# Attention phase: evacuation of the two value-product PSUM banks and the joining of even and odd head strips, redistributed over ScalarE, GpSimd and VectorE

A Trainium2 kernel in raw Bass, reviewed for correctness before it was run.

## The reference

~~~python
import numpy as np
import jax
import jax.numpy as jnp
def _softmax(x, axis=-1):
    return jax.nn.softmax(x, axis=axis)
def _gelu(x):
    return jax.nn.gelu(x, approximate=True)
def _silu(x):
    return jax.nn.silu(x)
def _sigmoid(x):
    return jax.nn.sigmoid(x)
def _layernorm(x, axis=-1, eps=1e-05):
    m = jnp.mean(x, axis=axis, keepdims=True)
    v = jnp.var(x, axis=axis, keepdims=True)
    return (x - m) / jnp.sqrt(v + eps)
def _scatter_add(tgt, idx, src, axis=0):
    return tgt.at[idx].add(src)
def _segment_sum(src, seg, n):
    return jax.ops.segment_sum(src, seg, n)
kernel_name = 'mk_audio_tower_d1_tok_audfeat1024_r4_4cb25a'
def setup_inputs(seed: int=0):
    np.random.seed(seed)
    _w = jnp.asarray
    def _rec_inputs():
        import jax
        import jax.numpy as jnp
        _rk = jax.random.key(seed)
        x = -0.000125008 + 0.999885 * jax.random.normal(jax.random.fold_in(_rk, 1), (32, 375, 256), jnp.float32)
        return x
    x = _rec_inputs()
    def _L0_tok_setup():
        import jax, jax.numpy as jnp
        import numpy as np
        H = 32
        DECAY = 0.9
        key = jax.random.key(seed)
        ks = jax.random.split(key, 6)
        B, T, D = (8, 1024, 256)
        x = jax.random.normal(ks[0], (B, T, D), dtype=jnp.float32)
        s = 1.0 / np.sqrt(D)
        Wv = jax.random.normal(ks[1], (D, D), dtype=jnp.float32) * s
        bv = jax.random.normal(ks[2], (D,), dtype=jnp.float32) * s
        Wo = jax.random.normal(ks[3], (D, D), dtype=jnp.float32) * s
        bo = jax.random.normal(ks[4], (D,), dtype=jnp.float32) * s
        w = jnp.asarray(DECAY ** np.arange(H), dtype=jnp.float32)
        decay_w = w / jnp.sum(w)
        return {'x': x, 'Wv': Wv, 'bv': bv, 'Wo': Wo, 'bo': bo, 'decay_w': decay_w}
    _L0_tok_all = _L0_tok_setup()
    _L0_tok_in = {k: v for k, v in _L0_tok_all.items() if k in ('Wv', 'bv', 'Wo', 'bo', 'decay_w')}
    del _L0_tok_all
    def _L0_attn_setup():
        import jax, jax.numpy as jnp
        import numpy as np
        D_MODEL = 256
        N_HEADS = 16
        HEAD_DIM = D_MODEL // N_HEADS
        key = jax.random.key(seed)
        ks = jax.random.split(key, 9)
        s = 1.0 / np.sqrt(D_MODEL)
        inp = {'x': jax.random.normal(ks[0], (4, 512, D_MODEL), dtype=jnp.float32), 'wq': jax.random.uniform(ks[1], (D_MODEL, D_MODEL), jnp.float32, -s, s), 'bq': jax.random.uniform(ks[2], (D_MODEL,), jnp.float32, -s, s), 'wk': jax.random.uniform(ks[3], (D_MODEL, D_MODEL), jnp.float32, -s, s), 'bk': jax.random.uniform(ks[4], (D_MODEL,), jnp.float32, -s, s), 'wv': jax.random.uniform(ks[5], (D_MODEL, D_MODEL), jnp.float32, -s, s), 'bv': jax.random.uniform(ks[6], (D_MODEL,), jnp.float32, -s, s), 'wo': jax.random.uniform(ks[7], (D_MODEL, D_MODEL), jnp.float32, -s, s), 'bo': jax.random.uniform(ks[8], (D_MODEL,), jnp.float32, -s, s)}
        return inp
    _L0_attn_all = _L0_attn_setup()
    _L0_attn_in = {k: v for k, v in _L0_attn_all.items() if k in ('wq', 'bq', 'wk', 'bk', 'wv', 'bv', 'wo', 'bo')}
    del _L0_attn_all
    def _L0_ffn_setup():
        import jax, jax.numpy as jnp
        import numpy as np
        HIDDEN = 256
        N_ROUTED = 16
        N_SHARED = 2
        TOP_K = 2
        MID_R = HIDDEN // 4
        MID_S = HIDDEN // 2
        key = jax.random.key(seed)
        ks = jax.random.split(key, 8)
        s = 0.02
        return {'x': jax.random.normal(ks[0], (2, 256, HIDDEN), dtype=jnp.float32), 'router_w': jax.random.normal(ks[1], (HIDDEN, N_ROUTED), dtype=jnp.float32) * s, 'wg_r': jax.random.normal(ks[2], (N_ROUTED, HIDDEN, MID_R), dtype=jnp.float32) * s, 'wu_r': jax.random.normal(ks[3], (N_ROUTED, HIDDEN, MID_R), dtype=jnp.float32) * s, 'wd_r': jax.random.normal(ks[4], (N_ROUTED, MID_R, HIDDEN), dtype=jnp.float32) * s, 'wg_s': jax.random.normal(ks[5], (N_SHARED, HIDDEN, MID_S), dtype=jnp.float32) * s, 'wu_s': jax.random.normal(ks[6], (N_SHARED, HIDDEN, MID_S), dtype=jnp.float32) * s, 'wd_s': jax.random.normal(ks[7], (N_SHARED, MID_S, HIDDEN), dtype=jnp.float32) * s}
    _L0_ffn_all = _L0_ffn_setup()
    _L0_ffn_in = {k: v for k, v in _L0_ffn_all.items() if k in ('router_w', 'wg_r', 'wu_r', 'wd_r', 'wg_s', 'wu_s', 'wd_s')}
    del _L0_ffn_all
    return {'x': x, 'L0_tok_Wv': _L0_tok_in['Wv'], 'L0_tok_bv': _L0_tok_in['bv'], 'L0_tok_Wo': _L0_tok_in['Wo'], 'L0_tok_bo': _L0_tok_in['bo'], 'L0_tok_decay_w': _L0_tok_in['decay_w'], 'L0_attn_wq': _L0_attn_in['wq'], 'L0_attn_bq': _L0_attn_in['bq'], 'L0_attn_wk': _L0_attn_in['wk'], 'L0_attn_bk': _L0_attn_in['bk'], 'L0_attn_wv': _L0_attn_in['wv'], 'L0_attn_bv': _L0_attn_in['bv'], 'L0_attn_wo': _L0_attn_in['wo'], 'L0_attn_bo': _L0_attn_in['bo'], 'L0_ffn_router_w': _L0_ffn_in['router_w'], 'L0_ffn_wg_r': _L0_ffn_in['wg_r'], 'L0_ffn_wu_r': _L0_ffn_in['wu_r'], 'L0_ffn_wd_r': _L0_ffn_in['wd_r'], 'L0_ffn_wg_s': _L0_ffn_in['wg_s'], 'L0_ffn_wu_s': _L0_ffn_in['wu_s'], 'L0_ffn_wd_s': _L0_ffn_in['wd_s']}
def reference(x, L0_tok_Wv, L0_tok_bv, L0_tok_Wo, L0_tok_bo, L0_tok_decay_w, L0_attn_wq, L0_attn_bq, L0_attn_wk, L0_attn_bk, L0_attn_wv, L0_attn_bv, L0_attn_wo, L0_attn_bo, L0_ffn_router_w, L0_ffn_wg_r, L0_ffn_wu_r, L0_ffn_wd_r, L0_ffn_wg_s, L0_ffn_wu_s, L0_ffn_wd_s):
    import jax
    import jax.numpy as jnp
    def _L0_tok_ref(x, Wv, bv, Wo, bo, decay_w):
        import jax, jax.numpy as jnp
        import numpy as np
        H = 32
        DECAY = 0.9
        B, T, D = x.shape
        Hlen = decay_w.shape[0]
        x_pad = jnp.pad(x, ((0, 0), (Hlen, 0), (0, 0)))
        kernel = jnp.broadcast_to(decay_w[:, None, None], (Hlen, 1, D))
        s = jax.lax.conv_general_dilated(x_pad, kernel, window_strides=(1,), padding='VALID', dimension_numbers=('NWC', 'WIO', 'NWC'), feature_group_count=D)
        attended = s @ Wv.T + bv * jnp.sum(decay_w)
        return attended @ Wo.T + bo
    def _L0_attn_ref(x, wq, bq, wk, bk, wv, bv, wo, bo):
        import jax, jax.numpy as jnp
        import numpy as np
        D_MODEL = 256
        N_HEADS = 16
        HEAD_DIM = D_MODEL // N_HEADS
        b, s, d = x.shape
        h, hd = (N_HEADS, HEAD_DIM)
        q = (x @ wq + bq).reshape(b, s, h, hd).transpose(0, 2, 1, 3)
        k = (x @ wk + bk).reshape(b, s, h, hd).transpose(0, 2, 1, 3)
        v = (x @ wv + bv).reshape(b, s, h, hd).transpose(0, 2, 1, 3)
        scores = jnp.einsum('bhqd,bhkd->bhqk', q, k) / jnp.sqrt(jnp.float32(hd))
        causal = jnp.tril(jnp.ones((s, s), dtype=bool))
        scores = jnp.where(causal, scores, -jnp.inf)
        weights = jax.nn.softmax(scores, axis=-1)
        attn = jnp.einsum('bhqk,bhkd->bhqd', weights, v)
        attn = attn.transpose(0, 2, 1, 3).reshape(b, s, d)
        return attn @ wo + bo
    def _L0_ffn_ref(x, router_w, wg_r, wu_r, wd_r, wg_s, wu_s, wd_s):
        import jax, jax.numpy as jnp
        import numpy as np
        HIDDEN = 256
        N_ROUTED = 16
        N_SHARED = 2
        TOP_K = 2
        MID_R = HIDDEN // 4
        MID_S = HIDDEN // 2
        orig_shape = x.shape
        flat = x.reshape(-1, orig_shape[-1])
        gs = jnp.einsum('td,ndm->tnm', flat, wg_s)
        us = jnp.einsum('td,ndm->tnm', flat, wu_s)
        out = jnp.einsum('tnm,nmd->td', jax.nn.silu(gs) * us, wd_s)
        logits = (flat @ router_w).astype(jnp.float32)
        probs = jax.nn.softmax(logits, axis=-1)
        weights, indices = jax.lax.top_k(probs, TOP_K)
        weights = weights / (weights.sum(axis=-1, keepdims=True) + 1e-09)
        weights = weights.astype(x.dtype)
        comb = jnp.sum(jax.nn.one_hot(indices, N_ROUTED, dtype=x.dtype) * weights[..., None], axis=1)
        g = jnp.einsum('td,edm->tem', flat, wg_r)
        u = jnp.einsum('td,edm->tem', flat, wu_r)
        h = jax.nn.silu(g) * u
        h = h * comb[:, :, None]
        out = out + jnp.einsum('tem,emd->td', h, wd_r)
        return out.reshape(orig_shape)
    h = _L0_tok_ref(x, L0_tok_Wv, L0_tok_bv, L0_tok_Wo, L0_tok_bo, L0_tok_decay_w)
    h = h + _L0_attn_ref(_layernorm(h, axis=-1), L0_attn_wq, L0_attn_bq, L0_attn_wk, L0_attn_bk, L0_attn_wv, L0_attn_bv, L0_attn_wo, L0_attn_bo)
    h = h + _L0_ffn_ref(_layernorm(h, axis=-1), L0_ffn_router_w, L0_ffn_wg_r, L0_ffn_wu_r, L0_ffn_wd_r, L0_ffn_wg_s, L0_ffn_wu_s, L0_ffn_wd_s)
    return h
_drawn_inputs = setup_inputs
def setup_inputs(seed=0):
    import zlib
    import numpy as np
    out = dict(_drawn_inputs(seed))
    spreads = {}
    factors = {'L0_attn_bq': 8.0,
     'L0_attn_bk': 8.0,
     'L0_ffn_router_w': 3.248,
     'L0_ffn_wg_r': 3.172,
     'L0_ffn_wu_r': 2.985,
     'L0_ffn_wd_r': 2.993}
    for name, (base, spread) in spreads.items():
        noise = np.random.default_rng([zlib.crc32(name.encode()), seed]).standard_normal(out[name].shape)
        drawn = base * np.exp(spread * noise) if base else spread * noise
        out[name] = jnp.asarray(drawn.astype(out[name].dtype))
    for name, factor in factors.items():
        out[name] = (out[name] * factor).astype(out[name].dtype)
    return out
~~~

## The kernel before

This version passed the check below.

Parts that the change does not touch are left out, as marked.

~~~python
from contextlib import ExitStack
import concourse.bass as bass
from concourse import mybir
F32 = mybir.dt.float32
F32R = mybir.dt.float32r
BF16 = mybir.dt.bfloat16
U32 = mybir.dt.uint32
ALU = mybir.AluOpType
ACT = mybir.ActivationFunctionType
AX = mybir.AxisListType
P = 128
BANK = 512
EPS = 1e-5
MASKED = -3.0e38
class Shapes:
    def __init__(self, x, decay_w, wg_r, wg_s):
        self.B, self.S_in, self.D = x.shape
        self.TAPS = decay_w.shape[0]
        self.S = self.S_in + 1
        self.KC = self.D // P
        self.H = 16
        self.HD = self.D // self.H
# ... lines 23 to 34 left out
class ExpertWeights:
    def __init__(self, sh, sb, sem, router_w, wg_r, wu_r, wd_r, wg_s, wu_s, wd_s):
        self.sh = sh
        C = sh.RC + sh.NS
# ... lines 39 to 45 left out
    def load(self, eng, name):
# ... lines 47 to 50 left out
        if name in ("gate", "up"):
            raw_, routed, common = (self.gate, wg_r, wg_s) if name == "gate" else (self.up, wu_r, wu_s)
            for k in range(2):
                for e2 in range(2):
                    one(raw_[:, k, 0:RC, sh.MR * e2:sh.MR * (e2 + 1)],
                        routed.rearrange("(c e) (k p) m -> e k p c m", e=2, k=2)[e2, k])
                one(raw_[:, k, RC:C, :], common.rearrange("n (k p) m -> k p n m", k=2)[k])
        elif name == "down":
            one(self.down[:, 0:RC, :], wd_r.rearrange("(c e) m d -> (e m) c d", e=2))
            one(self.down[:, RC:C, :], wd_s.rearrange("n m d -> m n d"))
        else:
            one(self.router[:, :, :], router_w.rearrange("(k p) e -> p k e", k=2))
def attention_phase(nc, sem, sh, front, experts, h2_dram, x, tok_Wv, tok_bv, tok_Wo, tok_bo, decay_w,
                    wq, bq, wk, bk, wv, bv, wo, bo):
    S, D, NT, T, B = sh.S, sh.D, sh.NT, sh.T, sh.B
    BAND = P + sh.TAPS
    GROUPS, UNITS = 4, 7
    CUT = [S - P * t for t in range(NT)]
    OFF = [0, CUT[0], CUT[0] + CUT[1]]
    PW = sum(CUT)
    ROWS = 3 * sh.HD
    with ExitStack() as ctx:
        def sb(name, shape, dt=F32):
            return ctx.enter_context(nc.sbuf_tensor(name, shape, dt))
        bank = [ctx.enter_context(nc.psum_tensor(f"bank{i}", [P, BANK], F32)) for i in range(8)]
        bank_max, bank_exp = bank[0:2], bank[2:4]
        bank_pv = bank[4:6]
        bank_dense = bank[6:8]
        ident = sb("ident", [P, P])
        ident_bf = sb("ident_bf", [P, P], BF16)
        causal = sb("causal", [P, 4, P], BF16)
        band = sb("band", [P, BAND])
        strip_half = sb("strip_half", [P, 2])
        minus_half = sb("minus_half", [P, NT])
        w_mix = [sb(f"w_mix_{s}", [P, 2, D], F32R) for s in ("hi", "lo")]
# ... lines 86 to 98 left out
        out_rows = [sb(f"out_rows{p}", [P, NT, D]) for p in range(2)]
        normed = sb("normed", [P, NT, D])
        stats = sb("stats", [P, NT, 6])
        moments = sb("moments", [P, NT, 2])
        var_eps = sb("var_eps", [P, NT])
        rstd = sb("rstd", [P, NT])
        q_rows = [sb(f"q_rows{p}", [P, 8, S], F32R) for p in range(2)]
        k_rows = [sb(f"k_rows{p}", [P, 8, S], F32R) for p in range(2)]
        val = [sb(f"val{p}", [P, NT, 8, 64]) for p in range(2)]
        neg_max = sb("neg_max", [P, NT, 2, 8])
        maxT = [sb(f"maxT_{s}", [8, 2, S], F32R) for s in ("hi", "lo")]
        probs = [sb(f"probs{p}", [P, 4, PW]) for p in range(2)]
        even_attn = sb("even_attn", [P, S])
        even_sum = sb("even_sum", [P, S])
        attn_raw = sb("attn_raw", [P, S])
        sums_swapped = sb("sums_swapped", [P, S])
        sums = sb("sums", [P, S])
        recip = sb("recip", [P, S])
        attnT = sb("attnT", [P, 2, S])
        passed_dve, passed_pool, passed_sp = (sem(f"passed_{e}") for e in ("dve", "pool", "sp"))
        x_loaded = [sem(f"x_loaded{p}") for p in range(2)]
        rows_loaded = [[sem(f"rows_loaded{p}_{h}") for h in range(2)] for p in range(2)]
        max_loaded = [[sem(f"max_loaded{p}_{h}") for h in range(2)] for p in range(2)]
        stored = [sem(f"stored{p}") for p in range(2)]
        dense_done = sem("dense_done")
        dense_hi = sem("dense_hi")
        dense_read = sem("dense_read")
        moments_done = sem("moments_done")
        s_stats = sem("s_stats")
        var_done = sem("var_done")
        rstd_done = sem("rstd_done")
        normed_done = sem("normed_done")
        resid_done = sem("resid_done")
        max_scores = sem("max_scores")
        max_taken = sem("max_taken")
        exp_scores = sem("exp_scores")
        exp_done = sem("exp_done")
        probs_masked = sem("probs_masked")
        pv_done = sem("pv_done")
        even_kept = sem("even_kept")
        pv_read = sem("pv_read")
        sums_ready = sem("sums_ready")
        recip_done = sem("recip_done")
        attn_done = sem("attn_done")
        flat0 = probs[0][:, :, :].rearrange("p a b -> p (a b)")
        flat1 = probs[1][:, :, :].rearrange("p a b -> p (a b)")
        raw = {n: flat0[:, 512 * i:512 * (i + 1)].rearrange("p (k d) -> p k d", k=2)
               for i, n in enumerate(("wq", "wk", "wv", "tv", "to"))}
        perm = {n: flat1[:, 512 * i:512 * (i + 1)].rearrange("p (k d) -> p k d", k=2)
                for i, n in enumerate(("wq", "wk"))}
        toT = flat1[:, 1024:1536].rearrange("p (k d) -> p k d", k=2)
        bvb = flat1[:, 2048:2304].rearrange("p (k m) -> p k m", k=2)
        row = flat1[0:1, 2304:2304 + P + BAND]
# ... lines 152 to 159 left out
        taps_dram = nc.dram_tensor("taps_row", [1, P + BAND], F32, kind="Internal").ap()
# ... lines 161 to 164 left out
        with nc.Block() as block:
# ... lines 166 to 180 left out
            MIX_LOADS, QKV_LOADS, LATE_LOADS = 16 * 6, 16 * 5, 16 * 3
# ... lines 182 to 297 left out
        FIRST, LAST = -3, B
        LOOP_FROM, LOOPS = 1, (B - 6) // 2
        DENSE = 16
# ... lines 301 to 346 left out
        MAX_UNITS = [(0, (0, 1, 2, 3)), (1, (0, 1)), (1, (2, 3)), (2, (0,)), (2, (1,)), (2, (2,)), (2, (3,))]
        EXP_UNITS = [(0, (0,)), (0, (1,)), (0, (2,)), (0, (3,)), (1, (0, 1)), (1, (2, 3)), (2, (0, 1, 2, 3))]
        KEYS_OF = [P, 2 * P, S]
        with nc.Block() as block:
            @block.tensor
            def _(eng):
# ... lines 353 to 413 left out
                def out_rows_(st, n):
                    if n == 0:
                        eng.wait_ge(attn_done, st.at(-1, 2, 2))
                    ps = open_bank(st, f"out{n}")
                    for m, t in enumerate([(0, 1), (2,)][n]):
# ... lines 419 to 422 left out
                    close(last)
                def max_T(st, half, shift):
                    ps = open_bank(st, f"maxT{half}")
                    eng.wait_ge(max_taken, st.at(shift, GROUPS * UNITS, 2 * UNITS * (half + 1)))
                    for t in range(NT):
                        last = eng.transpose(ps[0:8, t * P:t * P + T[t]], neg_max[0:T[t], t, half, :],
                                             ident[0:T[t], 0:T[t]])
                    close(last)
                def scores_for_max(st, g, u):
                    n = g * UNITS + u
                    par = n % 2
                    if u == 0 and g % 2 == 0:
                        eng.wait_ge(rows_loaded[(st.b + 1) % 2][g // 2], st.turn(1, 192, 192))
                    if not (st.b + 1 == 0 and isinstance(st.i, int) and n < 2):
                        eng.wait_ge(max_taken, st.at(1, GROUPS * UNITS, n - 1))
                    ps = bank_max[par]
                    t, heads = MAX_UNITS[u]
# ... lines 440 to 452 left out
                def scores_for_exp(st, g, u):
                    n = g * UNITS + u
                    par = n % 2
                    if u == 0 and g % 2 == 0:
                        eng.wait_ge(max_loaded[st.b % 2][g // 2], st.turn(0, 64, 64))
                    if not (st.b == 0 and isinstance(st.i, int) and n < 2):
                        eng.wait_ge(exp_done, st.at(0, GROUPS * UNITS, n - 1))
                    ps = bank_exp[par]
                    t, heads = EXP_UNITS[u]
# ... lines 462 to 465 left out
                        slot = 4 * (g // 2) + j
                        last = eng.matmul(ps[0:T[t], m * w:(m + 1) * w],
                                          k[64 * c:64 * c + 64, slot, t * P:t * P + T[t]],
                                          q[64 * c:64 * c + 64, slot, t * P:S],
                                          start=(m == 0), stop=(m == len(heads) - 1), skip_group_check=True)
                    last.then_inc(exp_scores, 1)
                def products_with_values(st, g, shift, t):
                    par = (st.b + shift) % 2
                    e = g % 2
                    if g == 0 and t == 0:
                        eng.wait_ge(dense_read, st.read_before("val1"))
                    if t == 0 and not (st.b == 0 and isinstance(st.i, int) and g < 2):
                        eng.wait_ge(pv_read if e else even_kept, st.at(shift, 2, g // 2))
                    eng.wait_ge(probs_masked, st.at(shift, GROUPS * NT, g * NT + t + 1))
                    kk = T[t]
                    for j in range(4):
                        last = eng.matmul(bank_pv[e][32 * j:32 * j + 32, t * P:S],
                                          val[par][0:kk, t, 4 * (g // 2) + j, 32 * e:32 * e + 32],
                                          probs[g % 2][0:kk, j, OFF[t]:OFF[t] + CUT[t]],
                                          start=(t == 0), stop=(t == NT - 1),
                                          tile_position=(0, 32 * j), skip_group_check=True)
                    if t == NT - 1:
                        last.then_inc(pv_done, 1)
                def step(st):
                    for n in range(GROUPS * UNITS):
                        g, u = divmod(n, UNITS)
                        if st.maxima:
                            scores_for_max(st, g, u)
                        if st.attend:
                            scores_for_exp(st, g, u)
                        if st.front and n in (1, 2):
                            hid_rows(st, n - 1)
                        if n == 3 and st.attend:
                            max_T(st, 1, 0)
                        if 2 <= u < 2 + NT:
                            if g == 0 and st.finish:
                                products_with_values(st, 3, -1, u - 2)
                            if g > 0 and st.attend:
                                products_with_values(st, g - 1, 0, u - 2)
                        if st.maxima and n in (5, 26):
                            values(st, (5, 26).index(n))
                        if st.front and n in (7, 8):
                            normed_T(st, n - 7)
# ... lines 509 to 512 left out
                        if n == 16 and st.maxima:
                            max_T(st, 0, 1)
                        if st.finish and n in (18, 19):
                            out_rows_(st, n - 18)
                        if st.mix and n in (23, 24):
                            conv(st, n - 23)
                run_steps(eng, step)
            @block.scalar
            def _(eng):
                def take_hi(st, name, dst, rows=P, bias=None):
                    par, k = st.product(name)
                    eng.wait_ge(dense_done, k + 1)
                    src = bank_dense[par][0:rows, 0:S]
                    if bias is None:
                        ins = eng.activation(dst, src, ACT.Copy)
                    else:
                        ins = eng.activation(dst, src, ACT.Identity, bias=bias)
                    ins.then_inc(dense_hi, 1)
                def keep_even(st, half):
                    if not (isinstance(st.i, int) and st.b == 0 and half == 0):
                        eng.wait_ge(pv_read, st.at(0, 2, half))
                    eng.wait_ge(pv_done, st.at(0, GROUPS, 2 * half + 1))
                    eng.activation(even_attn[:, :], bank_pv[0][:, 0:S], ACT.Copy, scale=strip_half[:, 0:1])
                    eng.activation(even_sum[:, :], bank_pv[0][:, 0:S], ACT.Copy, scale=strip_half[:, 1:2])\
                        .then_inc(even_kept, 1)
                def exps(st, g, u):
                    n = g * UNITS + u
                    if u == 0 and not (isinstance(st.i, int) and st.b == 0 and g < 2):
                        eng.wait_ge(pv_done, st.at(0, GROUPS, g - 1))
                    eng.wait_ge(exp_scores, st.at(0, GROUPS * UNITS, n + 1))
                    t, heads = EXP_UNITS[u]
                    w = CUT[t]
                    first = heads[0]
                    eng.activation(probs[g % 2][0:T[t], first:first + len(heads), OFF[t]:OFF[t] + w],
                                   bank_exp[n % 2][0:T[t], 0:len(heads) * w].rearrange("k (m w) -> k m w", w=w),
                                   ACT.Exp).then_inc(exp_done, 1)
                def step(st):
                    for n in range(GROUPS * UNITS):
                        g, u = divmod(n, UNITS)
                        if st.attend:
                            exps(st, g, u)
                        if n == 3 and st.attend:
                            take_hi(st, "maxT1", maxT[0][0:8, 1, :], 8)
                        if st.front and n in (7, 8):
                            take_hi(st, f"nT{n - 7}", nT[st.b % 2][0][:, n - 7, :])
                        if n in (12, 26) and st.attend:
                            keep_even(st, n // 14)
                        if st.front and n in (10, 11):
                            if n == 10:
                                if not (isinstance(st.i, int) and st.b == -2):
                                    for h in range(2):
                                        eng.wait_ge(rows_loaded[(st.b + 1) % 2][h], st.turn(1, 192, 192))
                            take_hi(st, f"q{n - 10}", q_flat[0][:, n - 10, :], bias=bias_q[:, n - 10:n - 9])
                        if st.front and n in (12, 13):
                            take_hi(st, f"k{n - 12}", k_flat[0][:, n - 12, :], bias=bias_k[:, n - 12:n - 11])
                        if n == 16 and st.maxima:
                            take_hi(st, "maxT0", maxT[0][0:8, 0, :], 8)
                        if st.mix and n in (23, 24):
                            take_hi(st, f"conv{n - 23}", mixed[0][:, n - 23, :])
                run_steps(eng, step)
            @block.vector
            def _(eng):
                HALF_1_AT, HALF_0_AT = (5, 10, 12, 13, 14, 15), (19, 21, 22, 23, 26, 27)
                HI = ["maxT1", "nT0", "nT1", "q0", "q1", "k0", "k1", "maxT0", "conv0", "conv1"]
                def take_lo(st, name, dst, hi, rows=P, bias=None):
                    par, k = st.product(name)
                    eng.wait_ge(dense_hi, st.hi_at + [m for m in HI if m in st.dense].index(name) + 1)
                    src = bank_dense[par][0:rows, 0:S]
                    if bias is None:
                        ins = eng.tensor_tensor(dst, src, hi.bitcast(F32), ALU.subtract)
                    else:
                        ins = eng.scalar_tensor_tensor(out=dst, in0=src, scalar=bias, in1=hi.bitcast(F32),
                                                       op0=ALU.add, op1=ALU.subtract)
                    ins.then_inc(dense_read, 1)
                def maxima(st, g, u):
                    n = g * UNITS + u
                    eng.wait_ge(max_scores, st.at(1, GROUPS * UNITS, n + 1))
                    t, heads = MAX_UNITS[u]
                    hf, e = g // 2, g % 2
# ... lines 592 to 596 left out
                def hid_out(st, n):
                    par, k = st.product(f"hid{n}")
                    if n == 0 and not (isinstance(st.i, int) and st.b < 0):
                        eng.wait_ge(resid_done, st.at(0, NT, NT))
                    eng.wait_ge(dense_done, k + 1)
                    for m, t in enumerate([(0, 1), (2,)][n]):
                        last = eng.tensor_tensor(hid[st.b % 2][0:T[t], t, :], bank_dense[par][0:T[t], m * D:(m + 1) * D],
                                                 bias_mix[0:T[t], :], ALU.add)
                    last.then_inc(dense_read, 1)
                def norm_stats(st):
# ... lines 607 to 610 left out
                    for t in range(NT):
                        wait_alone(eng, s_stats, st.at(2, NT, t + 1), passed_dve)
                        eng.bn_aggr(moments[0:T[t], t, :], stats[0:T[t], t, :]).then_inc(moments_done, 1)
                def norm(st):
                    eng.wait_ge(rstd_done, st.at(2, 1, 1))
                    for t in range(NT):
                        eng.tensor_scalar(normed[0:T[t], t, :], hid[st.b % 2][0:T[t], t, :],
                                          moments[0:T[t], t, 0:1], rstd[0:T[t], t:t + 1],
                                          ALU.subtract, ALU.mult).then_inc(normed_done, 1)
                def values(st, n):
                    par, k = st.product(f"val{n}")
                    eng.wait_ge(dense_done, k + 1)
                    for m, t in enumerate([(0, 1), (2,)][n]):
                        dst = val[(st.b + 1) % 2][0:T[t], t, :, :].rearrange("k a (q f) -> k a q f", q=4)[:, :, 0::3, :]
                        src = bank_dense[par][0:T[t], m * D:(m + 1) * D].rearrange("k (a e f) -> k a e f", e=2, f=16)
                        b = bias_v[0:T[t], :].rearrange("k (a e f) -> k a e f", e=2, f=16)
                        last = eng.tensor_tensor(dst, src, b, ALU.add)
                    last.then_inc(dense_read, 1)
                def out_sum(st, n):
                    if n == 0:
                        eng.wait_ge(resid_done, st.at(-1, NT, NT))
                        if not (isinstance(st.i, int) and st.b - 1 < 2):
                            eng.wait_ge(stored[(st.b - 1) % 2], st.turn(-3, 32, 32))
                    par, k = st.product(f"out{n}")
                    eng.wait_ge(dense_done, k + 1)
                    for m, t in enumerate([(0, 1), (2,)][n]):
                        last = eng.tensor_tensor(out_rows[(st.b - 1) % 2][0:T[t], t, :],
                                          bank_dense[par][0:T[t], m * D:(m + 1) * D],
                                          resid[(st.b - 1) % 2][0:T[t], t, :], ALU.add)
                    last.then_inc(dense_read, 1)
                def gather_sums(st, half, shift, piece):
                    if piece == 0:
                        eng.wait_ge(even_kept, st.at(shift, 2, half + 1))
                        eng.wait_ge(pv_done, st.at(shift, GROUPS, 2 * half + 2))
                        if not (isinstance(st.i, int) and st.b + shift == 0 and half == 0):
                            eng.wait_ge(attn_done, st.at(shift, 2, half))
                        eng.scalar_tensor_tensor(out=attn_raw[:, :], in0=bank_pv[1][:, 0:S], scalar=strip_half[:, 1:2],
                                                 in1=even_attn[:, :], op0=ALU.mult, op1=ALU.add)
                        eng.scalar_tensor_tensor(out=sums_swapped[:, :], in0=bank_pv[1][:, 0:S],
                                                 scalar=strip_half[:, 0:1], in1=even_sum[:, :],
                                                 op0=ALU.mult, op1=ALU.add).then_inc(pv_read, 1)
                    elif piece == 1:
                        wait_alone(eng, pv_read, st.at(shift, 2, half + 1), passed_dve)
                        eng.stream_shuffle(sums[:, :], sums_swapped[:, :], [(i + 16) % 32 for i in range(32)])\
                            .then_inc(sums_ready, 1)
                    else:
                        if piece == 2:
                            eng.wait_ge(sums_ready, st.at(shift, 2, half + 1))
                        cols = slice((piece - 2) * (S // 4), (piece - 1) * (S // 4))
                        eng.reciprocal(recip[:, cols], sums[:, cols]).then_inc(recip_done, 1)
                def step(st):
                    for n in range(GROUPS * UNITS):
                        g, u = divmod(n, UNITS)
                        if st.maxima:
                            maxima(st, g, u)
                        if st.front and n in (2, 3):
                            hid_out(st, n - 2)
                            if n == 3:
                                norm_stats(st)
                        if n == 4 and st.attend:
                            take_lo(st, "maxT1", maxT[1][0:8, 1, :], maxT[0][0:8, 1, :], 8)
                        if n == 5 and st.front:
                            norm(st)
                        if st.finish and n in HALF_1_AT:
                            gather_sums(st, 1, -1, HALF_1_AT.index(n))
                        if st.maxima and n in (6, 27):
                            values(st, (6, 27).index(n))
                        if st.front and n in (8, 9):
                            j = n - 8
# ... lines 680 to 686 left out
                        if n == 17 and st.maxima:
                            take_lo(st, "maxT0", maxT[1][0:8, 0, :], maxT[0][0:8, 0, :], 8)
                        if st.attend and n in HALF_0_AT:
                            gather_sums(st, 0, 0, HALF_0_AT.index(n))
                        if st.finish and n in (19, 20):
                            out_sum(st, n - 19)
                        if st.mix and n in (24, 25):
# ... lines 694 to 696 left out
                FULL_HI = len(HI)
# ... lines 698 to 703 left out
            def _(eng):
                def mask(st, g, t):
                    last_unit = (4, 6, 7)[t]
                    wait_alone(eng, exp_done, st.at(0, GROUPS * UNITS, g * UNITS + last_unit), passed_pool)
                    d = T[t]
                    blk = probs[g % 2][0:d, :, OFF[t]:OFF[t] + d]
                    eng.affine_select(out=blk, in_=blk, compare_op=ALU.is_ge, fill=0.0, base=0,
                                      pattern=[[0, 4], [1, d]], channel_multiplier=-1).then_inc(probs_masked, 1)
                def norm_scale(st):
                    wait_alone(eng, moments_done, st.at(2, NT, NT), passed_pool)
                    eng.tensor_scalar(var_eps[:, :], moments[:, :, 1], EPS, None, ALU.add).then_inc(var_done, 1)
                    eng.wait_ge(var_done, st.at(2, 1, 1))
                    eng.tensor_tensor(rstd[:, :], var_eps[:, :], minus_half[:, :], ALU.pow).then_inc(rstd_done, 1)
                def normalise(st, half, shift):
                    if shift == 0:
                        if st.finish:
                            _, k = st.product("out1")
                            eng.wait_ge(dense_read, k + 1)
                    elif 0 <= st.real - 2:
                        eng.wait_ge(dense_read, st.read_before("out1"))
                    eng.wait_ge(recip_done, st.at(shift, 8, 4 * half + 4))
                    eng.tensor_tensor(attnT[:, half, :], attn_raw[:, :], recip[:, :], ALU.mult).then_inc(attn_done, 1)
                def residual(st):
                    par = (st.b + 1) % 2
                    eng.wait_ge(dense_read, st.read_before("hid1"))
                    if st.finish:
                        _, k = st.product("out1")
                        eng.wait_ge(dense_read, k + 1)
                    for t in range(NT):
                        eng.tensor_tensor(resid[par][0:T[t], t, :], hid[par][0:T[t], t, :],
                                          bias_o[0:T[t], :], ALU.add).then_inc(resid_done, 1)
                def step(st):
                    if st.front:
                        norm_scale(st)
                    for g in range(GROUPS):
                        if st.attend:
                            for t in range(NT):
                                mask(st, g, t)
                        if g == 1 and st.finish:
                            normalise(st, 1, -1)
                        if g == 2 and st.maxima:
                            residual(st)
                    if st.attend:
                        normalise(st, 0, 0)
                run_steps(eng, step)
            @block.sync
            def _(eng):
                def load_x(st):
                    for shift in (3, 4, 5) if st.b == FIRST else (5,):
                        if isinstance(st.i, int) and st.b + shift + 2 * st.i >= B:
                            continue
                        par = (st.b + shift) % 2
                        if shift == 5:
# ... lines 757 to 762 left out
                        eng.dma_start(x_in[par][0:sh.T_in[-1], NT - 1, :], x[n, full:, :])\
                            .then_inc(x_loaded[par], 16)
                def rows(st, half):
                    par = st.b % 2
                    if half == 0:
                        _, k = st.product("k1")
                        wait_alone(eng, dense_read, k + 1, passed_sp)
                    if st.attend:
                        eng.wait_ge(exp_done, st.at(0, GROUPS * UNITS, 2 * UNITS * (half + 1)))
                    for flat, dst, order in ((q_flat, q_rows, (0, 0, 1)), (k_flat, k_rows, (0, 1, 0))):
                        for c in range(2):
                            for n, part in enumerate(order):
                                eng.dma_start(dst[par][64 * c + 16 * n:64 * c + 16 * n + 16, 4 * half:4 * half + 4, :]
                                              .bitcast(F32),
                                              flat[part][64 * half:64 * half + 64, c, :].bitcast(F32)
                                              ).then_inc(rows_loaded[par][half], 16)
                def max_rows(st, half, shift):
                    par = (st.b + shift) % 2
                    _, k = st.product(f"maxT{half}")
                    eng.wait_ge(dense_read, k + 1)
                    for c in range(2):
                        for part in range(2):
                            row_ = 64 * c + ROWS + part
                            eng.dma_start(q_rows[par][row_:row_ + 1, 4 * half:4 * half + 4, :].bitcast(F32),
                                          maxT[part][4 * c:4 * c + 4, half, :].bitcast(F32)).then_inc(max_loaded[par][half], 16)
                def load_experts(st):
                    for h in range(2):
# ... lines 790 to 802 left out
                def step(st):
                    if st.attend:
                        max_rows(st, 1, 0)
                    if isinstance(st.i, int) and st.real == B - 1:
                        load_experts(st)
                    if st.front:
                        rows(st, 0)
                    if st.maxima:
                        max_rows(st, 0, 1)
                    if st.finish:
                        store(st)
                    if st.mix:
# ... lines 815 to 820 left out
def expert_phase(nc, sem, sh, experts, h2_dram, out):
    S, D, NT, T, B, E = sh.S, sh.D, sh.NT, sh.T, sh.B, sh.E
    RC = sh.RC
    C = RC + sh.NS
    RING = 4
    TILES = [(0, 1), (2,)]
    FULL = P * (NT - 1)
    with ExitStack() as ctx:
        def sb(name, shape, dt=F32):
            return ctx.enter_context(nc.sbuf_tensor(name, shape, dt))
        bank = [ctx.enter_context(nc.psum_tensor(f"ebank{i}", [P, BANK], F32)) for i in range(8)]
# ... lines 832 to 867 left out
        comb_dram = [nc.dram_tensor(f"comb_dram{p}", [E, S], F32, kind="Internal").ap() for p in range(2)]
# ... lines 869 to 898 left out
        SPLIT_AT = {0: 0, 2: 1, 4: 2, 9: 3}
        SPLIT = [("router", experts.router, w_router), ("gate", experts.gate, w_gate), ("up", experts.up, w_up),
                 ("down", experts.down, w_down)]
        LOOPS = (B - 2) // 2
# ... lines 903 to 927 left out
        ROUTE = 13
# ... lines 929 to 932 left out
        with nc.Block() as block:
# ... lines 934 to 1015 left out
            def _(eng):
# ... lines 1017 to 1022 left out
                def hi_of(st, shift, c):
# ... lines 1024 to 1028 left out
                    else:
                        eng.wait_ge(weighted_done, st.at(shift, RC, c - sh.NS + 1))
                        src = weighted[c % 2]
                    eng.activation(ring(hid_hi, st.n + shift, c)[:, :], src[:, :], ACT.Copy).then_inc(hi_done, 1)
                def keep_h2(st):
                    par = (st.n + 1) % 2
# ... lines 1035 to 1040 left out
                def split(n):
                    name, full, (hi, lo) = SPLIT[n]
                    eng.wait_ge(experts.loaded[name], experts.LOADS[name])
                    eng.activation(hi[:], full[:], ACT.Copy).then_inc(split_hi, 1)
                def step(st):
                    for c in range(C):
# ... lines 1047 to 1067 left out
            def _(eng):
                def gate_times_up(st, c):
                    k = c - 2 if c >= 2 else C - 2 + c
                    if k >= sh.NS and not (st.early(1) and c < 2):
                        eng.wait_ge(weighted_done, st.at(0 if c >= 2 else -1, RC, k - sh.NS + 1))
                    eng.wait_ge(tanh_done, st.at(0, C, c + 1))
                    eng.scalar_tensor_tensor(out=gated[c % 2][:, :], in0=tanh[c % 2][:, :], scalar=1.0,
# ... lines 1075 to 1081 left out
                def norm_stats(st):
# ... lines 1083 to 1086 left out
                    for t in range(NT):
                        wait_alone(eng, e_stats_done, st.at(1, NT, t + 1), passed_dve)
                        eng.bn_aggr(moments[0:T[t], t, :], stats[0:T[t], t, :]).then_inc(e_moments_done, 1)
                def norm(st):
                    eng.wait_ge(e_rstd_done, st.at(1, 1, 1))
                    for t in range(NT):
                        eng.tensor_scalar(normed[0:T[t], t, :], h2[(st.n + 1) % 2][0:T[t], t, :],
                                          moments[0:T[t], t, 0:1], rstd[0:T[t], t:t + 1],
                                          ALU.subtract, ALU.mult).then_inc(e_normed_done, 1)
                def routing(st, part):
                    count = [0]
                    def link(ins):
                        ins.then_inc(route, 1)
                        count[0] += 1
                        wait_alone(eng, route, st.at(1, ROUTE, part[1] + count[0]), passed_dve)
                    if part[0] == 0:
                        eng.wait_ge(prep_done, st.at(1, 4, 3))
                        eng.tensor_copy(logits[:, 0:NT - 1, :],
                                        bank_prep[0][:, 0:(NT - 1) * E].rearrange("p (t e) -> p t e", e=E))
                        eng.tensor_copy(logits[0:T[-1], NT - 1, :], bank_prep[0][0:T[-1], (NT - 1) * E:NT * E])\
                            .then_inc(prep_read, 1)
                        wait_alone(eng, prep_read, st.at(1, 4, 3), passed_dve)
                        for t in range(NT):
                            ins = eng.max(top[:, t, :], logits[:, t, :])
# ... lines 1111 to 1186 left out
            def _(eng):
# ... lines 1188 to 1196 left out
                def norm_scale(st):
                    wait_alone(eng, e_moments_done, st.at(1, NT, NT), passed_pool)
                    eng.tensor_scalar(var_eps[:, :], moments[:, :, 1], EPS, None, ALU.add).then_inc(e_var_done, 1)
                    eng.wait_ge(e_var_done, st.at(1, 1, 1))
                    eng.tensor_tensor(rstd[:, :], var_eps[:, :], minus_half[:, :], ALU.pow).then_inc(e_rstd_done, 1)
                def weigh(st, c):
# ... lines 1203 to 1206 left out
                    eng.tensor_tensor(weighted[c % 2][:, :], hidden[c % 2][:, :],
                                      comb_all[st.n % 2][:, c - sh.NS, :], ALU.mult).then_inc(weighted_done, 1)
                def step(st):
                    if st.prep:
# ... lines 1211 to 1251 left out
def audio_tower(nc, x, tok_Wv, tok_bv, tok_Wo, tok_bo, decay_w, wq, bq, wk, bk, wv, bv, wo, bo,
                router_w, wg_r, wu_r, wd_r, wg_s, wu_s, wd_s, out):
    sh = Shapes(x, decay_w, wg_r, wg_s)
    h2_dram = nc.dram_tensor("h2_dram", [sh.B, sh.S, sh.D], F32, kind="Internal").ap()
    with ExitStack() as ctx:
        def sem(name):
            return ctx.enter_context(nc.semaphore(name))
        def sb(name, shape, dt=F32):
            return ctx.enter_context(nc.sbuf_tensor(name, shape, dt))
        with ExitStack() as first_use:
            front = [[first_use.enter_context(nc.sbuf_tensor(f"{name}_{part}", [P, 2, sh.S], F32R))
# ... lines 1263 to 1267 left out
_INS = ['x', 'L0_tok_Wv', 'L0_tok_bv', 'L0_tok_Wo', 'L0_tok_bo', 'L0_tok_decay_w', 'L0_attn_wq', 'L0_attn_bq',
        'L0_attn_wk', 'L0_attn_bk', 'L0_attn_wv', 'L0_attn_bv', 'L0_attn_wo', 'L0_attn_bo', 'L0_ffn_router_w',
        'L0_ffn_wg_r', 'L0_ffn_wu_r', 'L0_ffn_wd_r', 'L0_ffn_wg_s', 'L0_ffn_wu_s', 'L0_ffn_wd_s']
def kernel(**inputs):
# ... lines 1272 to 1277 left out
    for name in _INS:
        a = _np.ascontiguousarray(inputs[name])
        arrays[f"in_{name}_dram"] = a
        args.append(nc.dram_tensor(f"in_{name}_dram", a.shape, _mybir.dt.from_np(a.dtype), kind="ExternalInput").ap())
    batch, tokens, dim = inputs["x"].shape
    out = nc.dram_tensor("out_0_dram", (batch, tokens + 1, dim), F32, kind="ExternalOutput").ap()
# ... lines 1284 to 1287 left out
~~~

## The change

The change takes the reading of `bank_pv` off VectorE. ScalarE now copies both the even and the odd bank through the `strip_half` masks into `attn_of` and `sum_of`. GpSimd adds the two halves into `attn_raw` and `sums_swapped`, and VectorE keeps only the shuffle and the four reciprocal pieces. `odd_kept` and `joined` replace `pv_read`, so the PE can reuse the odd bank as soon as ScalarE has copied it.

~~~diff
--- before.py
+++ after.py
@@ -107,10 +107,10 @@
         val = [sb(f"val{p}", [P, NT, 8, 64]) for p in range(2)]
         neg_max = sb("neg_max", [P, NT, 2, 8])
         maxT = [sb(f"maxT_{s}", [8, 2, S], F32R) for s in ("hi", "lo")]
         probs = [sb(f"probs{p}", [P, 4, PW]) for p in range(2)]
-        even_attn = sb("even_attn", [P, S])
-        even_sum = sb("even_sum", [P, S])
+        attn_of = [sb(f"attn_of_{e}", [P, S]) for e in ("even", "odd")]
+        sum_of = [sb(f"sum_of_{e}", [P, S]) for e in ("even", "odd")]
         attn_raw = sb("attn_raw", [P, S])
         sums_swapped = sb("sums_swapped", [P, S])
         sums = sb("sums", [P, S])
         recip = sb("recip", [P, S])
@@ -135,9 +135,10 @@
         exp_done = sem("exp_done")
         probs_masked = sem("probs_masked")
         pv_done = sem("pv_done")
         even_kept = sem("even_kept")
-        pv_read = sem("pv_read")
+        odd_kept = sem("odd_kept")
+        joined = sem("joined")
         sums_ready = sem("sums_ready")
         recip_done = sem("recip_done")
         attn_done = sem("attn_done")
         flat0 = probs[0][:, :, :].rearrange("p a b -> p (a b)")
@@ -474,9 +475,9 @@
                     e = g % 2
                     if g == 0 and t == 0:
                         eng.wait_ge(dense_read, st.read_before("val1"))
                     if t == 0 and not (st.b == 0 and isinstance(st.i, int) and g < 2):
-                        eng.wait_ge(pv_read if e else even_kept, st.at(shift, 2, g // 2))
+                        eng.wait_ge(odd_kept if e else even_kept, st.at(shift, 2, g // 2))
                     eng.wait_ge(probs_masked, st.at(shift, GROUPS * NT, g * NT + t + 1))
                     kk = T[t]
                     for j in range(4):
                         last = eng.matmul(bank_pv[e][32 * j:32 * j + 32, t * P:S],
@@ -527,15 +528,16 @@
                         ins = eng.activation(dst, src, ACT.Copy)
                     else:
                         ins = eng.activation(dst, src, ACT.Identity, bias=bias)
                     ins.then_inc(dense_hi, 1)
-                def keep_even(st, half):
-                    if not (isinstance(st.i, int) and st.b == 0 and half == 0):
-                        eng.wait_ge(pv_read, st.at(0, 2, half))
-                    eng.wait_ge(pv_done, st.at(0, GROUPS, 2 * half + 1))
-                    eng.activation(even_attn[:, :], bank_pv[0][:, 0:S], ACT.Copy, scale=strip_half[:, 0:1])
-                    eng.activation(even_sum[:, :], bank_pv[0][:, 0:S], ACT.Copy, scale=strip_half[:, 1:2])\
-                        .then_inc(even_kept, 1)
+                def keep(st, g, shift):
+                    half, e = divmod(g, 2)
+                    if not (isinstance(st.i, int) and st.b + shift == 0 and half == 0):
+                        eng.wait_ge(joined, st.at(shift, 2, half))
+                    eng.wait_ge(pv_done, st.at(shift, GROUPS, g + 1))
+                    eng.activation(sum_of[e][:, :], bank_pv[e][:, 0:S], ACT.Copy, scale=strip_half[:, 1 - e:2 - e])
+                    eng.activation(attn_of[e][:, :], bank_pv[e][:, 0:S], ACT.Copy, scale=strip_half[:, e:e + 1])\
+                        .then_inc(odd_kept if e else even_kept, 1)
                 def exps(st, g, u):
                     n = g * UNITS + u
                     if u == 0 and not (isinstance(st.i, int) and st.b == 0 and g < 2):
                         eng.wait_ge(pv_done, st.at(0, GROUPS, g - 1))
@@ -554,10 +556,12 @@
                         if n == 3 and st.attend:
                             take_hi(st, "maxT1", maxT[0][0:8, 1, :], 8)
                         if st.front and n in (7, 8):
                             take_hi(st, f"nT{n - 7}", nT[st.b % 2][0][:, n - 7, :])
-                        if n in (12, 26) and st.attend:
-                            keep_even(st, n // 14)
+                        if n == 5 and st.finish:
+                            keep(st, 3, -1)
+                        if n in (12, 19, 26) and st.attend:
+                            keep(st, (12, 19, 26).index(n), 0)
                         if st.front and n in (10, 11):
                             if n == 10:
                                 if not (isinstance(st.i, int) and st.b == -2):
                                     for h in range(2):
@@ -571,9 +575,9 @@
                             take_hi(st, f"conv{n - 23}", mixed[0][:, n - 23, :])
                 run_steps(eng, step)
             @block.vector
             def _(eng):
-                HALF_1_AT, HALF_0_AT = (5, 10, 12, 13, 14, 15), (19, 21, 22, 23, 26, 27)
+                HALF_1_AT, HALF_0_AT = (10, 12, 13, 14, 15), (22, 23, 25, 26, 27)
                 HI = ["maxT1", "nT0", "nT1", "q0", "q1", "k0", "k1", "maxT0", "conv0", "conv1"]
                 def take_lo(st, name, dst, hi, rows=P, bias=None):
                     par, k = st.product(name)
                     eng.wait_ge(dense_hi, st.hi_at + [m for m in HI if m in st.dense].index(name) + 1)
@@ -639,25 +643,15 @@
                                           resid[(st.b - 1) % 2][0:T[t], t, :], ALU.add)
                     last.then_inc(dense_read, 1)
                 def gather_sums(st, half, shift, piece):
                     if piece == 0:
-                        eng.wait_ge(even_kept, st.at(shift, 2, half + 1))
-                        eng.wait_ge(pv_done, st.at(shift, GROUPS, 2 * half + 2))
-                        if not (isinstance(st.i, int) and st.b + shift == 0 and half == 0):
-                            eng.wait_ge(attn_done, st.at(shift, 2, half))
-                        eng.scalar_tensor_tensor(out=attn_raw[:, :], in0=bank_pv[1][:, 0:S], scalar=strip_half[:, 1:2],
-                                                 in1=even_attn[:, :], op0=ALU.mult, op1=ALU.add)
-                        eng.scalar_tensor_tensor(out=sums_swapped[:, :], in0=bank_pv[1][:, 0:S],
-                                                 scalar=strip_half[:, 0:1], in1=even_sum[:, :],
-                                                 op0=ALU.mult, op1=ALU.add).then_inc(pv_read, 1)
-                    elif piece == 1:
-                        wait_alone(eng, pv_read, st.at(shift, 2, half + 1), passed_dve)
+                        wait_alone(eng, joined, st.at(shift, 2, half + 1), passed_dve)
                         eng.stream_shuffle(sums[:, :], sums_swapped[:, :], [(i + 16) % 32 for i in range(32)])\
                             .then_inc(sums_ready, 1)
                     else:
-                        if piece == 2:
+                        if piece == 1:
                             eng.wait_ge(sums_ready, st.at(shift, 2, half + 1))
-                        cols = slice((piece - 2) * (S // 4), (piece - 1) * (S // 4))
+                        cols = slice((piece - 1) * (S // 4), piece * (S // 4))
                         eng.reciprocal(recip[:, cols], sums[:, cols]).then_inc(recip_done, 1)
                 def step(st):
                     for n in range(GROUPS * UNITS):
                         g, u = divmod(n, UNITS)
@@ -722,8 +716,16 @@
                     elif 0 <= st.real - 2:
                         eng.wait_ge(dense_read, st.read_before("out1"))
                     eng.wait_ge(recip_done, st.at(shift, 8, 4 * half + 4))
                     eng.tensor_tensor(attnT[:, half, :], attn_raw[:, :], recip[:, :], ALU.mult).then_inc(attn_done, 1)
+                def join(st, half, shift):
+                    if not (isinstance(st.i, int) and st.b + shift == 0 and half == 0):
+                        eng.wait_ge(sums_ready, st.at(shift, 2, half))
+                    eng.wait_ge(even_kept, st.at(shift, 2, half + 1))
+                    eng.wait_ge(odd_kept, st.at(shift, 2, half + 1))
+                    eng.tensor_tensor(attn_raw[:, :], attn_of[0][:, :], attn_of[1][:, :], ALU.add)
+                    eng.tensor_tensor(sums_swapped[:, :], sum_of[0][:, :], sum_of[1][:, :], ALU.add)\
+                        .then_inc(joined, 1)
                 def residual(st):
                     par = (st.b + 1) % 2
                     eng.wait_ge(dense_read, st.read_before("hid1"))
                     if st.finish:
@@ -738,10 +740,14 @@
                     for g in range(GROUPS):
                         if st.attend:
                             for t in range(NT):
                                 mask(st, g, t)
+                        if g == 0 and st.finish:
+                            join(st, 1, -1)
                         if g == 1 and st.finish:
                             normalise(st, 1, -1)
+                        if g == 2 and st.attend:
+                            join(st, 0, 0)
                         if g == 2 and st.maxima:
                             residual(st)
                     if st.attend:
                         normalise(st, 0, 0)
~~~

## The check

The check is the build for the chip, then a run in the instruction-level simulator with its race detector on. The run must end, and the outputs must be finite and agree with the reference within bounds. The ways it can end:

A. it passes
B. a data race: two accesses to the same memory (SBUF, PSUM or DRAM) that nothing orders, a PSUM bank conflict among them
C. a semaphore race: a wait that different increments can meet, or an increment or clear that is not ordered with a wait and can change what the wait sees
D. deadlock or hang: instructions wait on each other for ever, whether the build finds the cycle, the simulator stops, or the run times out
E. NaN or inf turns up in an output or on the way
F. wrong values: finite, but they differ from the reference by more than the check allows
G. a read of memory that was never written or still holds another tile's data, or an access out of bounds
H. the build refuses the kernel: no space, an operand or instruction that the hardware rules do not allow, or a check of the builder such as low-precision accumulation
I. the chip stops the program with an error

## The review, before the run

**PSUM banks 4 and 5.** In the batch steps the PE writes them and ScalarE is now the only reader. `keep` waits `pv_done` at `4b+g+1`. The PE's next write of the same parity waits `odd_kept if e else even_kept` at `2b + g//2`. For g=0..3 that means the copies of groups 2 and 3 of the previous batch, then groups 0 and 1 of this one. The increment sits on the second activation, and both activations read the bank. The old `keep_even` relied on in-order completion in the same way. Safe.

**`attn_of`, `sum_of`.** ScalarE writes them and GpSimd reads them after `even_kept` and `odd_kept` reach `2b+half+1`. The rewrite waits `joined` at `2b+half`, so every earlier join has finished. Only batch 0, half 0 skips this wait, where the needed count is zero. Safe.

**`sums_swapped`, `sums`.** `join` waits `sums_ready` at `2b+half` before it writes, so the previous shuffle has read its input. The shuffle waits `joined`. The old reciprocals have finished with `sums`, because GpSimd ran the previous `normalise`, which waits all four `recip_done` increments, before the next `join`.

**`recip`.** New reciprocals follow `joined`, and the join follows the previous `normalise` in the GpSimd queue. The second add cannot complete before that earlier multiply. Safe.

**`attn_raw`: least trust.** The old wait on `attn_done` is gone, since reader (`normalise`) and writer (`join`) are now both on GpSimd.
- Write to read is ordered by semaphores: `joined`, shuffle, `sums_ready`, `recip_done`, `normalise`.
- Read to next write, half 1 to half 0: `out_rows_` at n=18 waits `attn_done`, and the PE issues `scores_for_exp` 19 and 20 after it. The group 2 masks need those exps before `join(st, 0, 0)`.
- Read to next write, half 0 to half 1: in front steps GpSimd waits its own later `var_done`. In steps 30 to 32 there is no `norm_scale`, so only queue order remains.

That last case is a write after a read on identical partitions. Each Q7 core serves its own 16 partitions in order, and the Trainium skill's GPSIMD Engine Reference warns only of reads of another core's partitions. It is a hazard only if the detector refuses program order for same-engine write-after-read.

**Deadlock.**
- ScalarE at n=5 waits for group 3 of the previous batch, which the PE issues at n=2..4. That needs masks from the previous step and `odd_kept` from n=19 of that step.
- GpSimd's `join(st, 1, -1)` needs exps through n=6 and the copy at n=5. VectorE consumes it at n=10.
- `join(st, 0, 0)` needs exps through n=20 and the copy at n=19. VectorE consumes it at n=22 and ScalarE needs it at n=26.
- The PE at n=24 needs maxima unit 22, which VectorE issues before its gather at n=22.
- No cycle appears, also in step 32, which has only finish work.

**Counts.** Per batch there are two `even_kept`, two `odd_kept`, two `joined`, two `sums_ready` and eight `recip_done`. Both position tuples have five entries: one shuffle and four reciprocals of 94 columns, covering 376. Each semaphore has one incrementing engine.

**Values.** For e=0 the sum uses column 1 and the attention column 0. For e=1 they swap. These are the old masks, and the addition is the same. Four 32-row outputs fill all 128 partitions, and t=0 covers columns 0 to S, so nothing unwritten is read.

**Operands and space.** GpSimd reads only SBUF. The pointer scale on a Copy activation was already in use. Two more `[P, S]` fp32 tensors cost 3008 bytes per partition. The visible tensors plus an estimate of the hidden ones come to about 190 KB, against roughly 208 KiB usable according to the Trainium skill's SBUF page. One extra semaphore is harmless.

Chances: A 79%, B 9%, C 1%, D 4%, E 1%, F 2%, G 1%, H 3%, I 0%.
Forecast: A.

## The result

The version failed with a data race.

~~~text
RaceCondition: Single-core race (core 0)
WRITE(attn_raw) without proper synchronization with prior op READ(attn_raw) which is Pool instruction #713, but this WRITE is only synchronized with Pool instructions through #712.
Prior Instruction I-6067 :  PL TensorTensor wait:S[recip_done]>=236 out=[dt.float32@attnT_set:[[752, 128], [1, 376]]] in=[dt.float32@attn_raw_set:[[376, 128], [1, 376]], dt.float32@recip_set:[[376, 128], [1, 376]]] op=AluOpType.mult  update:S[attn_done]++1
Current Instruction I-6080 :  PL TensorTensor wait:S[odd_kept]>=60 out=[dt.float32@attn_raw_set:[[376, 128], [1, 376]]] in=[dt.float32@attn_of_even_set:[[376, 128], [1, 376]], dt.float32@attn_of_odd_set:[[376, 128], [1, 376]]] op=AluOpType.add 
~~~

## The repair

A later version passed the same check. Against the failing version:

~~~diff
--- before.py
+++ after.py
@@ -709,23 +709,25 @@
                     eng.wait_ge(var_done, st.at(2, 1, 1))
                     eng.tensor_tensor(rstd[:, :], var_eps[:, :], minus_half[:, :], ALU.pow).then_inc(rstd_done, 1)
                 def normalise(st, half, shift):
                     if shift == 0:
                         if st.finish:
                             _, k = st.product("out1")
                             eng.wait_ge(dense_read, k + 1)
                     elif 0 <= st.real - 2:
                         eng.wait_ge(dense_read, st.read_before("out1"))
+                    eng.wait_ge(joined, st.at(shift, 2, half + 1))
                     eng.wait_ge(recip_done, st.at(shift, 8, 4 * half + 4))
                     eng.tensor_tensor(attnT[:, half, :], attn_raw[:, :], recip[:, :], ALU.mult).then_inc(attn_done, 1)
                 def join(st, half, shift):
                     if not (isinstance(st.i, int) and st.b + shift == 0 and half == 0):
                         eng.wait_ge(sums_ready, st.at(shift, 2, half))
+                        eng.wait_ge(attn_done, st.at(shift, 2, half))
                     eng.wait_ge(even_kept, st.at(shift, 2, half + 1))
                     eng.wait_ge(odd_kept, st.at(shift, 2, half + 1))
                     eng.tensor_tensor(attn_raw[:, :], attn_of[0][:, :], attn_of[1][:, :], ALU.add)
                     eng.tensor_tensor(sums_swapped[:, :], sum_of[0][:, :], sum_of[1][:, :], ALU.add)\
                         .then_inc(joined, 1)
                 def residual(st):
                     par = (st.b + 1) % 2
                     eng.wait_ge(dense_read, st.read_before("hid1"))
                     if st.finish:
~~~

## Which parts matter

Each of these was run through the same check:

- only the part of the repair at lines 718 to 718 (from `eng.wait_ge(recip_done, st.at(shift, 8, 4 * half + 4))`) of the failing version: failed with a data race, as before
- only the part of the repair at lines 723 to 723 (from `eng.wait_ge(even_kept, st.at(shift, 2, half + 1))`) of the failing version: passed the check

## Why

The fault is in `join`. Its first add overwrites `attn_raw`, and in the reported case no wait in it covers the previous reader of that buffer, the multiply in `normalise`. Both now run on GpSimd. The old code wrote `attn_raw` from VectorE behind `eng.wait_ge(attn_done, st.at(shift, 2, half))`. The change deletes that line and gives `join` only `sums_ready`, `even_kept` and `odd_kept`.

The definition of `st.at` is left out. Read as count per batch times batch plus offset, it fits both numbers in the message:
- The prior instruction waits `recip_done` at 236 = 8·29 + 4. It is `normalise(st, 0, 0)` for batch 29, the last Pool operation of step 29.
- The current instruction waits `odd_kept` at 60 = 2·29 + 1 + 1. It is `join(st, 1, -1)` for batch 29, in step 30.

The phrase "only synchronized with Pool instructions through #712" can be followed in the code:
1. `odd_kept` at 60 means that ScalarE has copied group 3 of batch 29.
2. That copy waited for `pv_done` of group 3, and those matmuls waited for `probs_masked` of group 3.
3. The last increment there is the third mask of group 3, which is the Pool operation just before `normalise(st, 0, 0)`. It fits #712, and the multiply is then #713.

`sums_ready` at 59 adds nothing, because that shuffle comes before the reciprocals which the multiply waited for. The PE does wait for the multiply's `attn_done`, but in the printed code only in `out_rows_` at n=18 of step 30. `join(st, 1, -1)` follows the group 0 masks, before that wait can feed back to Pool.

Earlier steps are covered by accident. `norm_scale` opens every front step and makes Pool wait for `var_done`, which a Pool operation later than the previous multiply increments. The front work is for batch b+2, so step 29 is its last and step 30 is the first without it. This agrees with step 30 being the first complaint. The opposite direction, half 1 to half 0 in one step, is ordered through `attn_done` at n=18, the PE's later score matmuls, their exps and the group 2 masks.

The line that repairs it is `eng.wait_ge(attn_done, st.at(shift, 2, half))` in `join`. For this pair it waits for 2·29 + 1 = 59, which is the increment of the multiply in question. For half 0 it waits for 2b, the total of all earlier halves. It stands under the condition that skips batch 0, half 0, where there is no earlier reader. With this part alone the check passed. It states the missing order directly for every batch, so for the program as the checker sees it this is a cure.

The other line, `eng.wait_ge(joined, st.at(shift, 2, half + 1))` in `normalise`, has nothing to do with the fault. Alone it left the data race as before. It is also implied already: `recip_done` follows `sums_ready`, which follows `joined`.

The evidence does not settle whether steps 31 and 32 would be reported too. Their pattern is the same, but the run stopped at the first race.

## On a chip

Harm on a chip is unlikely, though no chip run is shown. The Trainium skill's GPSIMD Engine Reference says that each Q7 core serves its own 16 partitions and starts the next instruction once its share of the previous one is done, and both instructions here use the same partitions of `attn_raw`. On that account each core reads before it overwrites, so mainly the checker objects.

## The review in hindsight

The review found the exact place and then dismissed it. It wrote "In steps 30 to 32 there is no `norm_scale`, so only queue order remains", which is the reported pair, and gave B 9%. The step that went wrong was to answer with the chip's core mapping and treat the detector's view as a remote condition: "It is a hazard only if the detector refuses program order for same-engine write-after-read." The check is the simulator with its race detector, so that condition was the whole question, and it was left open.

The code gave hints before any run. `norm_scale` waits on Pool's own `var_done` between two dependent Pool operations, and VectorE waits on its own `s_stats` and `pv_read`. Those are reads after writes, but they suggest that this kernel avoids leaning on queue order between dependent operations of one engine. The diff also deletes an `attn_done` wait on exactly this buffer without a replacement. An ordering that holds in front steps only through an unrelated `var_done` wait deserved far more than 9%.

## What to carry to other kernels

When a change moves a buffer's writer onto the engine of its reader, do not drop the wait that ordered the old pair. This race detector does not take queue order on GpSimd as ordering a write after an earlier read. For each rewrite of a buffer, name the semaphore that proves the last read complete, and trace it separately in the last steps of a software pipeline, where stages that supplied an ordering by accident have stopped.
